# A change to a kernel

A Trainium2 kernel in Tile for eight cores. Each change is traced through the code before it is run; then its result is given, and at the end why.

## The reference

~~~python
import numpy as np
import jax
import jax.numpy as jnp
def _softmax(x, axis=-1):
    return jax.nn.softmax(x, axis=axis)
def _gelu(x):
    return jax.nn.gelu(x, approximate=True)
def _silu(x):
    return jax.nn.silu(x)
def _sigmoid(x):
    return jax.nn.sigmoid(x)
def _layernorm(x, axis=-1, eps=1e-05):
    m = jnp.mean(x, axis=axis, keepdims=True)
    v = jnp.var(x, axis=axis, keepdims=True)
    return (x - m) / jnp.sqrt(v + eps)
def _scatter_add(tgt, idx, src, axis=0):
    return tgt.at[idx].add(src)
def _segment_sum(src, seg, n):
    return jax.ops.segment_sum(src, seg, n)
kernel_name = 'mk_recurrent_d1_jaxref_r2_9a3359'
def setup_float32(seed: int=0):
    np.random.seed(seed)
    _w = jnp.asarray
    def _L0_attn_setup():
        import jax, jax.numpy as jnp
        import numpy as np
        D_MODEL = 512
        N_HEADS = 16
        D_K = D_MODEL // N_HEADS
        WINDOW = 256
        NEG_INF = -1e+30
        key = jax.random.key(0)
        ks = jax.random.split(key, 9)
        d = D_MODEL
        scale = 0.02
        return {'x': jax.random.normal(ks[0], (1, 1024, d), dtype=jnp.float32), 'Wq': jax.random.normal(ks[1], (d, d), dtype=jnp.float32) * scale, 'bq': jax.random.normal(ks[2], (d,), dtype=jnp.float32) * scale, 'Wk': jax.random.normal(ks[3], (d, d), dtype=jnp.float32) * scale, 'bk': jax.random.normal(ks[4], (d,), dtype=jnp.float32) * scale, 'Wv': jax.random.normal(ks[5], (d, d), dtype=jnp.float32) * scale, 'bv': jax.random.normal(ks[6], (d,), dtype=jnp.float32) * scale, 'Wo': jax.random.normal(ks[7], (d, d), dtype=jnp.float32) * scale, 'bo': jax.random.normal(ks[8], (d,), dtype=jnp.float32) * scale}
    _L0_attn_in = _L0_attn_setup()
    def _L0_ffn_setup():
        import jax, jax.numpy as jnp
        import numpy as np
        MAX_VAL = 100.0
        key = jax.random.key(0)
        k1, k2, k3 = jax.random.split(key, 3)
        B, S, D_IN, D_OUT = (4, 4096, 512, 512)
        x = jax.random.normal(k1, (B, S, D_IN), dtype=jnp.float32)
        weights = jax.random.normal(k2, (D_OUT, D_IN), dtype=jnp.float32)
        scale = jnp.ones((D_OUT,), dtype=jnp.float32)
        bias = jax.random.normal(k3, (D_OUT,), dtype=jnp.float32)
        return {'x': x, 'weights': weights, 'scale': scale, 'bias': bias}
    _L0_ffn_in = _L0_ffn_setup()
    _d = {'L0_attn_x': _L0_attn_in['x'], 'L0_attn_Wq': _L0_attn_in['Wq'], 'L0_attn_bq': _L0_attn_in['bq'], 'L0_attn_Wk': _L0_attn_in['Wk'], 'L0_attn_bk': _L0_attn_in['bk'], 'L0_attn_Wv': _L0_attn_in['Wv'], 'L0_attn_bv': _L0_attn_in['bv'], 'L0_attn_Wo': _L0_attn_in['Wo'], 'L0_attn_bo': _L0_attn_in['bo'], 'L0_ffn_weights': _L0_ffn_in['weights'], 'L0_ffn_scale': _L0_ffn_in['scale'], 'L0_ffn_bias': _L0_ffn_in['bias']}
    _x0 = _d['L0_attn_x']
    _d['L0_attn_x'] = jax.random.normal(jax.random.fold_in(jax.random.key(0), 1), (8, 1024, 512), dtype=_x0.dtype)
    del _x0
    return _d
def reference_float32(L0_attn_x, L0_attn_Wq, L0_attn_bq, L0_attn_Wk, L0_attn_bk, L0_attn_Wv, L0_attn_bv, L0_attn_Wo, L0_attn_bo, L0_ffn_weights, L0_ffn_scale, L0_ffn_bias):
    def _L0_attn_ref(x, Wq, bq, Wk, bk, Wv, bv, Wo, bo):
        import jax, jax.numpy as jnp
        import numpy as np
        D_MODEL = 512
        N_HEADS = 16
        D_K = D_MODEL // N_HEADS
        WINDOW = 256
        NEG_INF = -1e+30
        B, L, D = x.shape
        H, dk, W = (N_HEADS, D_K, WINDOW)
        def proj(Wm, bm):
            y = jnp.einsum('bld,ed->ble', x, Wm) + bm
            return y.reshape(B, L, H, dk).transpose(0, 2, 1, 3)
        q = proj(Wq, bq)
        k = proj(Wk, bk)
        v = proj(Wv, bv)
        scores = jnp.einsum('bhid,bhjd->bhij', q, k) / jnp.sqrt(jnp.asarray(dk, x.dtype))
        if W < L:
            im = jnp.arange(L) % W
            tile_mask = im[:, None] >= im[None, :]
            scores = jnp.where(tile_mask, scores, NEG_INF)
        probs = jax.nn.softmax(scores, axis=-1)
        attn = jnp.einsum('bhij,bhjd->bhid', probs, v)
        out = attn.transpose(0, 2, 1, 3).reshape(B, L, D)
        out = jnp.einsum('bld,ed->ble', out, Wo) + bo
        return out
    def _L0_ffn_ref(x, weights, scale, bias):
        import jax, jax.numpy as jnp
        import numpy as np
        MAX_VAL = 100.0
        w = (weights >= 0.0).astype(x.dtype) * 2.0 - 1.0
        y = jnp.einsum('bsi,oi->bso', x, w)
        y = y * scale + bias
        y = jnp.clip(y, -MAX_VAL, MAX_VAL)
        return y
    x = L0_attn_x
    xn = _layernorm(x, axis=-1)
    s = _L0_attn_ref(xn, L0_attn_Wq, L0_attn_bq, L0_attn_Wk, L0_attn_bk, L0_attn_Wv, L0_attn_bv, L0_attn_Wo, L0_attn_bo)
    g = _silu(_L0_ffn_ref(xn, L0_ffn_weights, L0_ffn_scale, L0_ffn_bias))
    x = x + s * g
    return x
_drawn_inputs = setup_float32
def setup_float32(seed=0):
    import zlib
    import numpy as np
    out = dict(_drawn_inputs(seed))
    spreads = {'L0_ffn_scale': (1.0, 0.2)}
    factors = {'L0_attn_bq': 22.212, 'L0_attn_bk': 64.0, 'L0_ffn_bias': 3.253}
    for name, (base, spread) in spreads.items():
        noise = np.random.default_rng([zlib.crc32(name.encode()), seed]).standard_normal(out[name].shape)
        drawn = base * np.exp(spread * noise) if base else spread * noise
        out[name] = jnp.asarray(drawn.astype(out[name].dtype))
    for name, factor in factors.items():
        out[name] = (out[name] * factor).astype(out[name].dtype)
    return out
def setup_inputs():
    return {k: jnp.asarray(v).astype(jnp.bfloat16) for k, v in setup_float32(0).items()}
def reference(**inputs):
    out = reference_float32(**{k: v.astype(jnp.float32) for k, v in inputs.items()})
    return jax.tree.map(lambda v: v.astype(jnp.bfloat16), out)
~~~

## The kernel

This version passes the check below.

~~~python
import numpy as np
import concourse.tile as tile
from concourse import mybir
from concourse.libnrt import PhysicalAddress, get_dma_mask_from_physical, logical_to_physical_core_id
BF = mybir.dt.bfloat16
F32 = mybir.dt.float32
ALU = mybir.AluOpType
ACT = mybir.ActivationFunctionType
SCALE = float(1.0 / np.sqrt(32.0))
POOL, SP = mybir.EngineType.Pool, mybir.EngineType.SP
def to_rank0(arm, rank=None):
    rank = arm.logical % 8 if rank is None else rank
    first = arm.logical - arm.logical % 8
    src = logical_to_physical_core_id(first + rank, arm.node_id_4, trn_type="TRN2")
    dst = logical_to_physical_core_id(first, arm.node_id_4, trn_type="TRN2")
    return PhysicalAddress.from_phys(dst), get_dma_mask_from_physical(src, dst)
def input_shard_spec():
    return {"L0_attn_x": (("core_a", "core_b", "hbm"), None, None)}
def kernel(tc, ins, outs):
    nc = tc.nc
    x = ins["L0_attn_x"]
    out = outs[0]
    Wq, Wk, Wv, Wo, Wf = "L0_attn_Wq", "L0_attn_Wk", "L0_attn_Wv", "L0_attn_Wo", "L0_ffn_weights"
    with (
        tc.sbuf_pool(name="const", bufs=1) as cp,
        tc.sbuf_pool(name="work", bufs=2) as wp,
        tc.psum_pool(name="ps_sc", bufs=3) as ps_sc,
        tc.psum_pool(name="ps_o", bufs=1) as ps_o,
        tc.psum_pool(name="ps_p", bufs=1) as ps_p,
    ):
        x_sb = cp.tile([128, 8, 512], BF, name="x_sb")
        xr = x[0].rearrange("(c b r) d -> c r b d", c=4, b=8, r=32)
        w_sb = {k: cp.tile([128, 4, 512], BF, name="w_" + k) for k in (Wq, Wk, Wv, Wf, Wo)}
        def load_x(b0, b1, engs):
            for c in range(4):
                engs[c % len(engs)].dma_start(x_sb[c * 32:(c + 1) * 32, b0:b1, :], xr[c][:, b0:b1, :])
        def load_w(key, eng, e0=0, e1=4):
            eng.dma_start(w_sb[key][:, e0:e1, :], ins[key][e0 * 128:e1 * 128, :].rearrange("(c p) d -> p c d", p=128))
        def load_row(key):
            t = cp.tile([128, 512], BF, name="r_" + key)
            nc.sync.dma_start(t[:], ins[key][None, :].broadcast_to([128, 512]))
            return t
        load_x(0, 2, (nc.sync, nc.scalar))
        load_w(Wk, nc.sync, 0, 1)
        load_w(Wq, nc.scalar, 0, 1)
        load_w(Wk, nc.sync, 1, 4)
        load_w(Wq, nc.scalar, 1, 4)
        load_w(Wv, nc.sync)
        load_x(2, 4, (nc.sync,))
        bv = load_row("L0_attn_bv")
        load_w(Wf, nc.sync)
        fb = load_row("L0_ffn_bias")
        load_w(Wo, nc.sync)
        load_x(4, 8, (nc.sync,))
        bo = load_row("L0_attn_bo")
        def load_col(key):
            t = cp.tile([128, 4], BF, name="c_" + key)
            nc.gpsimd.dma_start(t[:], ins[key].rearrange("(c p) -> p c", p=128), allow_slow_non_contiguous=True)
            return t
        ident = cp.tile([128, 128], BF, name="ident")
        nc.gpsimd.memset(ident[:], 1.0)
        nc.gpsimd.affine_select(out=ident[:], in_=ident[:], compare_op=ALU.is_equal, fill=0.0, base=0, pattern=[[-1, 128]], channel_multiplier=1)
        mhalf = cp.tile([128, 8], F32, name="mhalf")
        nc.gpsimd.memset(mhalf[:], -0.5)
        bkq = cp.tile([128, 4, 2], F32, name="bkq")
        bq = load_col("L0_attn_bq")
        bk = load_col("L0_attn_bk")
        sc_b = load_col("L0_ffn_scale")
        mask = cp.tile([128, 4, 32], BF, name="mask")
        def build_mask():
            nc.gpsimd.tensor_copy(bkq[:, :, 0], bk[:])
            nc.gpsimd.tensor_copy(bkq[:, :, 1], bq[:])
            nc.gpsimd.memset(mask[:], 1.0)
            for c in range(4):
                nc.gpsimd.affine_select(out=mask[c * 32:(c + 1) * 32], in_=mask[c * 32:(c + 1) * 32], compare_op=ALU.is_ge, fill=0.0,
                                        base=0, pattern=[[0, 4], [1, 32]], channel_multiplier=-1)
            nc.gpsimd.memset(V[:, :, :, 32:33], 1.0)
            nc.gpsimd.tensor_copy(scf[:], sc_b[:])
            nc.gpsimd.tensor_scalar(fbh[:], fb[:], 0.5, None, ALU.mult)
        maskf = mask[:].rearrange("p c r -> p (c r)")
        xn = cp.tile([128, 8, 512], BF, name="xn")
        xnT = cp.tile([128, 4, 1024], BF, name="xnT")
        WTqk = cp.tile([128, 2, 4, 512], BF, name="wT_qk")
        WT = {k: cp.tile([128, 4, 512], BF, name="wT_" + k) for k in (Wv, Wf, Wo)}
        WT[Wq] = WTqk[:, 0]
        WT[Wk] = WTqk[:, 1]
        KQT = [cp.tile([128, 2, 1024], BF, name=f"KQT{g}") for g in range(4)]
        KT = [t[:, 0] for t in KQT]
        QT = [t[:, 1] for t in KQT]
        V = cp.tile([128, 8, 16, 33], BF, name="V")
        G = cp.tile([128, 8, 512], BF, name="G")
        GB = cp.tile([128, 8, 512], BF, name="GB")
        attn = xn
        every = cp.tile([128, 8, 8, 512], BF, name="every")
        stats = cp.tile([128, 8, 6], F32, name="stats")
        mv = cp.tile([128, 8, 2], F32, name="mv")
        ve = cp.tile([128, 8], F32, name="ve")
        rstd = cp.tile([128, 8], F32, name="rstd")
        scf = cp.tile([128, 4], F32, name="scf")
        wbin = cp.tile([128, 4, 512], BF, name="wbin")
        fbh = cp.tile([128, 512], BF, name="fbh")
        def ptile(pool, shape, dt):
            if pool == "pp":
                return ps_p.tile(shape, dt, tag="pp", name="fill_pp")
            return ps_sc.tile(shape, dt, tag="sc", name="fill_sc")
        def copy(eng, dst, src):
            if eng == "A":
                nc.scalar.copy(dst, src)
            else:
                nc.vector.tensor_copy(dst, src)
        def add_col(eng, dst, src, col):
            if eng == "A":
                nc.scalar.activation(dst, src, ACT.Identity, bias=col)
            else:
                nc.vector.tensor_scalar(dst, src, col, None, ALU.add)
        def ln_bn(b):
            nc.vector.bn_stats(stats[:, b, :], x_sb[:, b, :])
        def ln_rstd(c):
            b0, b1 = 2 * c, 2 * c + 2
            for b in range(b0, b1):
                nc.vector.bn_aggr(mv[:, b, :], stats[:, b, :])
            nc.vector.tensor_scalar(ve[:, b0:b1], mv[:, b0:b1, 1], 1e-5, None, ALU.add)
            nc.gpsimd.tensor_tensor(rstd[:, b0:b1], ve[:, b0:b1], mhalf[:, b0:b1], ALU.pow)
        def ln_apply(c):
            for b in range(2 * c, 2 * c + 2):
                nc.vector.tensor_scalar(xn[:, b, :], x_sb[:, b, :], mv[:, b, 0:1], rstd[:, b:b + 1], ALU.subtract, ALU.mult)
        def warm(n):
            pt = ps_sc.tile([128, 128], BF, tag="sc", name="warm")
            for _ in range(n):
                nc.tensor.transpose(pt[:], ident[:], ident[:])
        def qk_T(ec, pool, eng):
            pt = ptile(pool, [128, 2, 4, 128], BF)
            for i, k in enumerate((Wq, Wk)):
                for dc in range(4):
                    nc.tensor.transpose(pt[:, i, dc, :], w_sb[k][:, ec, dc * 128:(dc + 1) * 128], ident[:])
            copy(eng, WTqk[:, :, :, ec * 128:(ec + 1) * 128], pt[:])
        def w_T(k, engs):
            pt = ptile("sc", [128, 4, 4, 128], BF)
            for ec in range(4):
                for dc in range(4):
                    nc.tensor.transpose(pt[:, ec, dc, :], w_sb[k][:, ec, dc * 128:(dc + 1) * 128], ident[:])
            for i in range(2):
                copy(engs[i], WT[k][:, :, i * 256:i * 256 + 256].rearrange("p d (e q) -> p e d q", e=2), pt[:, 2 * i:2 * i + 2])
        def x_T(c, pool, eng):
            pt = ptile(pool, [128, 4, 256], BF)
            for i in range(2):
                for dc in range(4):
                    nc.tensor.transpose(pt[:, dc, i * 128:(i + 1) * 128], xn[:, 2 * c + i, dc * 128:(dc + 1) * 128], ident[:])
            copy(eng, xnT[:, :, c * 256:(c + 1) * 256], pt[:])
        def proj_KQ(c, g, pool, split=False):
            t0 = c * 256
            ps = ptile(pool, [128, 2, 256], F32)
            for i, key in enumerate((Wk, Wq)):
                for dc in range(4):
                    nc.tensor.matmul(ps[:, i, :], WT[key][:, dc, g * 128:(g + 1) * 128], xnT[:, dc, t0:t0 + 256], start=dc == 0, stop=dc == 3, skip_group_check=True)
            if split:
                for i in range(2):
                    add_col("AD"[i], KQT[g][:, i, t0:t0 + 256], ps[:, i, :], bkq[:, g, i:i + 1])
            else:
                nc.vector.tensor_tensor(KQT[g][:, :, t0:t0 + 256], ps[:], bkq[:, g, :, None].broadcast_to([128, 2, 256]), ALU.add)
        def proj_V(b0, n, pool):
            ps = ptile(pool, [128, n, 512], F32)
            for i in range(n):
                for dc in range(4):
                    nc.tensor.matmul(ps[:, i, :], xnT[:, dc, (b0 + i) * 128:(b0 + i + 1) * 128], WT[Wv][:, dc, :], start=dc == 0, stop=dc == 3)
            for i in range(n):
                nc.vector.tensor_tensor(V[:, b0 + i, :, 0:32], ps[:, i, :].rearrange("p (h d) -> p h d", h=16), bv[:].rearrange("p (h d) -> p h d", h=16), ALU.add)
        gy = {}
        def proj_G(b, pool):
            ps = ptile(pool, [128, 512], F32)
            for dc in range(4):
                nc.tensor.matmul(ps[:], xnT[:, dc, b * 128:(b + 1) * 128], WT[Wf][:, dc, :], start=dc == 0, stop=dc == 3)
            y = wp.tile([128, 512], BF, name="gy")
            nc.vector.tensor_tensor(y[:], ps[:], fbh[:], ALU.add)
            gy[b] = wp.tile([128, 512], BF, name="gyc")
            nc.vector.tensor_scalar(gy[b][:], y[:], 50.0, -50.0, ALU.min, ALU.max)
        gth = {}
        def gate_a(b):
            gth[b] = wp.tile([128, 512], BF, name="gth")
            nc.scalar.activation(gth[b][:], gy[b][:], ACT.Tanh)
        def gate_b(b):
            nc.vector.scalar_tensor_tensor(G[:, b, :], gth[b][:], 1.0, gy[b][:], ALU.add, ALU.mult)
            t = wp.tile([128, 512], BF, name="gt")
            nc.gpsimd.tensor_tensor(t[:], G[:, b, :], bo[:], ALU.mult)
            nc.gpsimd.tensor_tensor(GB[:, b, :], t[:], x_sb[:, b, :], ALU.add)
        def scores(m, g, w):
            q0 = m * 256
            pairs = []
            for hp in range(2):
                sc = ps_sc.tile([128, 2, 512], F32, tag="sc", name="sc")
                pairs.append(sc)
            diag = w == m
            for k in range(2):
                kb = 2 * w + k
                qs = q0 + (128 if diag and k == 1 else 0)
                n = q0 + 256 - qs
                for h in range(4):
                    r = h * 32
                    nc.tensor.matmul(pairs[h // 2][:, h % 2, k * 256:k * 256 + n], KT[g][r:r + 32, kb * 128:(kb + 1) * 128],
                                     QT[g][r:r + 32, qs:qs + n], start=True, stop=True, skip_group_check=True)
            W = 384 if diag else 512
            pts = []
            for hp in range(2):
                pt = wp.tile([128, 2, 512], BF, name="pt", bufs=6)
                nc.scalar.activation(pt[:, :, 0:W], pairs[hp][:, :, 0:W], ACT.Exp, scale=SCALE)
                pts.append(pt)
            return pts
        def mask_diag(m, g, w, pts):
            if w != m:
                return
            for pt in pts:
                pv4 = pt[:].rearrange("p h (k c) -> p h k c", k=2)[:, :, :, 0:128]
                nc.vector.tensor_tensor(pv4, pv4, maskf[:, None, None, :].broadcast_to([128, 2, 2, 128]), ALU.mult)
        def pv(m, g, w, pts, o):
            diag = w == m
            for k in range(2):
                kb = 2 * w + k
                for qb in range(2):
                    if diag and k == 1 and qb == 0:
                        continue
                    col = k * 256 + (0 if diag and k == 1 else qb * 128)
                    for h in range(4):
                        nc.tensor.matmul(o[:, qb, h, :], pts[h // 2][:, h % 2, col:col + 128], V[:, kb, 4 * g + h, :],
                                         start=(w == 0 and k == 0 and qb == 0 and h == 0), stop=diag and k == qb, skip_group_check=True)
        def normalize(m, g, o):
            rc = wp.tile([128, 2, 4], F32, name="rc")
            nc.vector.reciprocal(rc[:], o[:, :, :, 32])
            nc.vector.tensor_tensor(attn[:, 2 * m:2 * m + 2, g * 128:(g + 1) * 128].rearrange("p q (h d) -> p q h d", h=4),
                                    o[:, :, :, 0:32], rc[:, :, :, None].broadcast_to([128, 2, 4, 32]), ALU.mult)
        mine = {}
        aTs = {}
        def attn_T(m, pool, eng):
            pt = ptile(pool, [128, 2, 4, 128], BF)
            for i in range(2):
                for ec in range(4):
                    nc.tensor.transpose(pt[:, i, ec, :], attn[:, 2 * m + i, ec * 128:(ec + 1) * 128], ident[:])
            aTs[m] = wp.tile([128, 2, 4, 128], BF, name="aT")
            copy(eng, aTs[m][:], pt[:])
        def proj_O(b, pool):
            ps = ptile(pool, [128, 512], F32)
            for ec in range(4):
                nc.tensor.matmul(ps[:], aTs[b // 2][:, b % 2, ec, :], WT[Wo][:, ec, :], start=ec == 0, stop=ec == 3)
            t1 = wp.tile([128, 512], BF, name="t1")
            nc.vector.tensor_tensor(t1[:], ps[:], G[:, b, :], ALU.mult)
            if b % 2 == 0:
                mine[b // 2] = wp.tile([128, 2, 512], BF, name="mine")
            nc.vector.tensor_tensor(mine[b // 2][:, b % 2, :], t1[:], GB[:, b, :], ALU.add)
            if b % 2 == 1:
                send(b // 2)
                store(b // 2)
        last = {}
        def last_T(g0, g1):
            pt = ptile("pp", [128, 2, g1 - g0, 128], BF)
            for i in range(2):
                for ec in range(g0, g1):
                    nc.tensor.transpose(pt[:, i, ec - g0, :], attn[:, 6 + i, ec * 128:(ec + 1) * 128], ident[:])
            if g0 == 0:
                last["aT"] = wp.tile([128, 2, 4, 128], BF, name="aT")
            nc.vector.tensor_copy(last["aT"][:, :, g0:g1, :], pt[:])
        def last_O(g0, g1):
            if g0 == 0:
                last["ps"] = ptile("sc", [128, 2, 512], F32)
            for i in range(2):
                for ec in range(g0, g1):
                    nc.tensor.matmul(last["ps"][:, i, :], last["aT"][:, i, ec, :], WT[Wo][:, ec, :], start=ec == 0, stop=ec == 3, skip_group_check=True)
        def last_out():
            ps = last["ps"]
            mine[3] = wp.tile([128, 2, 512], BF, name="mine")
            t1 = wp.tile([128, 512], BF, name="t1")
            nc.vector.tensor_tensor(t1[:], ps[:, 0, :], G[:, 6, :], ALU.mult)
            o7 = wp.tile([128, 512], BF, name="gt")
            nc.scalar.copy(o7[:], ps[:, 1, :])
            nc.vector.tensor_tensor(mine[3][:, 0, :], t1[:], GB[:, 6, :], ALU.add)
            send(3, 0)
            t2 = wp.tile([128, 512], BF, name="t1")
            nc.vector.tensor_tensor(t2[:], o7[:], G[:, 7, :], ALU.mult)
            nc.vector.tensor_tensor(mine[3][:, 1, :], t2[:], GB[:, 7, :], ALU.add)
            send(3, 1)
            store(3, 0)
            store(3, 1)
        orr = out.rearrange("n (c b r) d -> c r n b d", c=4, b=8, r=32)
        def prep_wf():
            nc.vector.tensor_scalar(wbin[:], w_sb[Wf][:], 0.0, 0.5, ALU.is_ge, ALU.subtract)
        def scale_wf(e0, e1):
            for ec in range(e0, e1):
                nc.scalar.activation(w_sb[Wf][:, ec, :], wbin[:, ec, :], ACT.Identity, scale=scf[:, ec:ec + 1])
        pre, post = {}, {}
        def P(n, f, *a):
            pre.setdefault(n, []).append((f, a))
        def S(n, f, *a):
            post.setdefault(n, []).append((f, a))
        P(0, proj_V, 0, 2, "sc")
        P(0, ln_apply, 1)
        P(0, x_T, 1, "pp", "D")
        S(0, proj_KQ, 0, 3, "pp")
        S(0, prep_wf)
        P(1, proj_KQ, 1, 0, "pp")
        S(1, proj_V, 2, 2, "sc")
        S(1, scale_wf, 0, 2)
        P(2, proj_KQ, 1, 1, "pp")
        S(2, scale_wf, 2, 4)
        S(2, w_T, Wo, "AD")
        S(2, ln_bn, 4)
        P(3, proj_KQ, 1, 2, "pp")
        S(3, ln_bn, 5)
        S(3, w_T, Wf, "AD")
        S(3, ln_rstd, 2)
        P(4, proj_KQ, 1, 3, "pp")
        S(4, attn_T, 0, "sc", "D")
        S(4, ln_apply, 2)
        P(5, proj_G, 0, "pp")
        S(5, ln_bn, 6)
        S(5, proj_G, 1, "sc")
        P(6, gate_a, 0)
        P(6, x_T, 2, "pp", "D")
        P(6, gate_b, 0)
        S(6, gate_a, 1)
        S(6, proj_O, 0, "sc")
        P(7, proj_KQ, 2, 0, "pp")
        P(7, gate_b, 1)
        S(7, ln_bn, 7)
        S(7, ln_rstd, 3)
        S(7, proj_O, 1, "sc")
        P(8, ln_apply, 3)
        P(8, proj_KQ, 2, 1, "pp")
        S(8, proj_V, 4, 2, "sc")
        P(9, x_T, 3, "pp", "D")
        S(9, proj_G, 2, "sc")
        P(10, proj_KQ, 2, 2, "pp")
        S(10, gate_a, 2)
        S(10, proj_G, 3, "sc")
        P(11, proj_KQ, 2, 3, "pp")
        S(11, gate_a, 3)
        S(11, gate_b, 2)
        S(12, gate_b, 3)
        P(13, attn_T, 1, "pp", "D")
        P(14, proj_O, 2, "pp")
        P(15, proj_O, 3, "pp")
        P(16, proj_KQ, 3, 0, "pp")
        P(17, proj_V, 6, 1, "pp")
        P(18, proj_V, 7, 1, "pp")
        P(19, proj_G, 4, "pp")
        S(20, gate_a, 4)
        P(20, proj_KQ, 3, 1, "pp")
        S(21, gate_b, 4)
        P(21, proj_G, 5, "pp")
        S(22, gate_a, 5)
        S(23, gate_b, 5)
        P(23, proj_KQ, 3, 2, "pp")
        P(25, attn_T, 2, "pp", "D")
        P(26, proj_O, 4, "pp")
        P(27, proj_KQ, 3, 3, "pp")
        P(28, proj_O, 5, "pp")
        P(30, proj_G, 6, "pp")
        S(30, gate_a, 6)
        P(32, gate_b, 6)
        P(33, proj_G, 7, "pp")
        S(33, gate_a, 7)
        P(35, gate_b, 7)
        P(38, last_T, 0, 3)
        P(39, last_O, 0, 3)
        waves = [(m, g, w) for m in range(4) for g in range(4) for w in range(m + 1)]
        otile = {}
        with (
            tc.collective(replica_groups=[list(range(8))], shared_outs=[every[:]], sems=5) as cc,
            tc.manual_schedule(engines={mybir.EngineType.PE, mybir.EngineType.DVE, mybir.EngineType.Activation}),
        ):
            def send(m, i=None):
                b0, nb = (2 * m, 2) if i is None else (2 * m + i, 1)
                src = mine[m][:, b0 - 2 * m:b0 - 2 * m + nb, :]
                for arm in tc.SwitchCoreId([POOL], n=256):
                    pa, mask = to_rank0(arm)
                    cc.remote_dma(every[:, arm.logical % 8, b0:b0 + nb, :], src, remote_sem=cc.sems[m if i is None else m + i],
                                  pid=pa.pnc, routing_id=pa.rid, dma_engine_mask=mask)
            def store(m, i=None):
                b0, nb = (2 * m, 2) if i is None else (2 * m + i, 1)
                sem = cc.sems[m if i is None else m + i]
                for arm in tc.SwitchCoreId([POOL, SP], n=256):
                    if arm.logical % 8:
                        continue
                    total = sum(to_rank0(arm, r)[1].bit_count() for r in range(8))
                    cc.wait_inc(sem, total, acquire=[every[:, :, b0:b0 + nb, :]])
                    for b in range(b0, b0 + nb):
                        for c in range(4):
                            nc.sync.dma_start(orr[c][:, :, b, :], every[c * 32:(c + 1) * 32, :, b, :])
            warm(16)
            qk_T(0, "sc", "A")
            ln_bn(0)
            ln_bn(1)
            ln_rstd(0)
            build_mask()
            warm(8)
            ln_apply(0)
            x_T(0, "pp", "D")
            qk_T(1, "sc", "A")
            proj_KQ(0, 0, "sc")
            ln_bn(2)
            proj_KQ(0, 1, "pp")
            qk_T(2, "sc", "A")
            ln_bn(3)
            ln_rstd(1)
            pts = {0: scores(*waves[0])}
            qk_T(3, "pp", "D")
            w_T(Wv, "DD")
            proj_KQ(0, 2, "pp")
            mask_diag(*waves[0], pts[0])
            for n, wv in enumerate(waves):
                m, g, w = wv
                if n + 1 < len(waves):
                    pts[n + 1] = scores(*waves[n + 1])
                for f, a in pre.get(n, []):
                    f(*a)
                if w == 0:
                    otile[g] = ps_o.tile([128, 2, 4, 33], F32, tag="o", name="o")
                pv(m, g, w, pts.pop(n), otile[g])
                if w == m:
                    normalize(m, g, otile[g])
                if n + 1 < len(waves):
                    mask_diag(*waves[n + 1], pts[n + 1])
                for f, a in post.get(n, []):
                    f(*a)
            last_T(3, 4)
            last_O(3, 4)
            last_out()
~~~

## The check

Each version is built for the chip and then run in the instruction-level simulator with its race detector on. The run must end, and the outputs must be finite and agree with the reference within bounds. A version can fail by a data race, a semaphore race, a deadlock, NaN or inf, wrong values, a read of memory that it has not written, or a refusal by the build. The simulator fills memory that was never written with NaN and refuses most reads of bytes that still belong to an earlier tile. Tile gives a tile its slot at its first write; tiles of one tag take their slots in the order in which the code first writes them, while other ready work may be reordered; a deadlock over slots is found when the kernel is built.

## Change 1, to the kernel above

~~~diff
--- before.py
+++ after.py
@@ -97,7 +97,7 @@
         ve = cp.tile([128, 8], F32, name="ve")
         rstd = cp.tile([128, 8], F32, name="rstd")
         scf = cp.tile([128, 4], F32, name="scf")
-        wbin = cp.tile([128, 4, 512], BF, name="wbin")
+        wbin = w_sb[Wf]
         fbh = cp.tile([128, 512], BF, name="fbh")
         def ptile(pool, shape, dt):
             if pool == "pp":
@@ -170,7 +170,7 @@
             ps = ptile(pool, [128, 512], F32)
             for dc in range(4):
                 nc.tensor.matmul(ps[:], xnT[:, dc, b * 128:(b + 1) * 128], WT[Wf][:, dc, :], start=dc == 0, stop=dc == 3)
-            y = wp.tile([128, 512], BF, name="gy")
+            y = wp.tile([128, 512], BF, name="gy", bufs=1)
             nc.vector.tensor_tensor(y[:], ps[:], fbh[:], ALU.add)
             gy[b] = wp.tile([128, 512], BF, name="gyc")
             nc.vector.tensor_scalar(gy[b][:], y[:], 50.0, -50.0, ALU.min, ALU.max)
@@ -183,101 +183,105 @@
             t = wp.tile([128, 512], BF, name="gt")
             nc.gpsimd.tensor_tensor(t[:], G[:, b, :], bo[:], ALU.mult)
             nc.gpsimd.tensor_tensor(GB[:, b, :], t[:], x_sb[:, b, :], ALU.add)
-        def scores(m, g, w):
-            q0 = m * 256
+        units = [[0, 1], [2, 3], [4, 5], [6], [7]]
+        def unit_waves(qbs):
+            if len(qbs) == 2:
+                m = qbs[0]
+                full = [[(2 * w, m, 2), (2 * w + 1, m, 2)] for w in range(m // 2)]
+                return full + [[(m, m, 2), (m + 1, m + 1, 1)]]
+            q = qbs[0]
+            return [[(kb, q, 1) for kb in range(0, 4)], [(kb, q, 1) for kb in range(4, q + 1)]]
+        waves = []
+        for u, qbs in enumerate(units):
+            for g in range(4):
+                ws = unit_waves(qbs)
+                for i, segs in enumerate(ws):
+                    waves.append((u, g, segs, i == 0, i == len(ws) - 1))
+        def width(segs):
+            return 128 * sum(n for _, _, n in segs)
+        def scores(u, g, segs, first, final):
             pairs = []
             for hp in range(2):
                 sc = ps_sc.tile([128, 2, 512], F32, tag="sc", name="sc")
                 pairs.append(sc)
-            diag = w == m
-            for k in range(2):
-                kb = 2 * w + k
-                qs = q0 + (128 if diag and k == 1 else 0)
-                n = q0 + 256 - qs
+            col = 0
+            for kb, q, n in segs:
                 for h in range(4):
                     r = h * 32
-                    nc.tensor.matmul(pairs[h // 2][:, h % 2, k * 256:k * 256 + n], KT[g][r:r + 32, kb * 128:(kb + 1) * 128],
-                                     QT[g][r:r + 32, qs:qs + n], start=True, stop=True, skip_group_check=True)
-            W = 384 if diag else 512
+                    nc.tensor.matmul(pairs[h // 2][:, h % 2, col:col + n * 128], KT[g][r:r + 32, kb * 128:(kb + 1) * 128],
+                                     QT[g][r:r + 32, q * 128:(q + n) * 128], start=True, stop=True, skip_group_check=True)
+                col += n * 128
             pts = []
             for hp in range(2):
                 pt = wp.tile([128, 2, 512], BF, name="pt", bufs=6)
-                nc.scalar.activation(pt[:, :, 0:W], pairs[hp][:, :, 0:W], ACT.Exp, scale=SCALE)
+                nc.scalar.activation(pt[:, :, 0:col], pairs[hp][:, :, 0:col], ACT.Exp, scale=SCALE)
                 pts.append(pt)
             return pts
-        def mask_diag(m, g, w, pts):
-            if w != m:
+        def mask_diag(u, g, segs, first, final, pts):
+            if not final:
                 return
             for pt in pts:
-                pv4 = pt[:].rearrange("p h (k c) -> p h k c", k=2)[:, :, :, 0:128]
-                nc.vector.tensor_tensor(pv4, pv4, maskf[:, None, None, :].broadcast_to([128, 2, 2, 128]), ALU.mult)
-        def pv(m, g, w, pts, o):
-            diag = w == m
-            for k in range(2):
-                kb = 2 * w + k
-                for qb in range(2):
-                    if diag and k == 1 and qb == 0:
-                        continue
-                    col = k * 256 + (0 if diag and k == 1 else qb * 128)
+                if len(units[u]) == 2:
+                    pv4 = pt[:].rearrange("p h (k c) -> p h k c", k=2)[:, :, :, 0:128]
+                    nc.vector.tensor_tensor(pv4, pv4, maskf[:, None, None, :].broadcast_to([128, 2, 2, 128]), ALU.mult)
+                else:
+                    c1 = width(segs)
+                    pv3 = pt[:, :, c1 - 128:c1]
+                    nc.vector.tensor_tensor(pv3, pv3, maskf[:, None, :].broadcast_to([128, 2, 128]), ALU.mult)
+        def pv(u, g, segs, first, final, pts, o):
+            col = 0
+            for si, (kb, q, n) in enumerate(segs):
+                for j in range(n):
                     for h in range(4):
-                        nc.tensor.matmul(o[:, qb, h, :], pts[h // 2][:, h % 2, col:col + 128], V[:, kb, 4 * g + h, :],
-                                         start=(w == 0 and k == 0 and qb == 0 and h == 0), stop=diag and k == qb, skip_group_check=True)
-        def normalize(m, g, o):
+                        nc.tensor.matmul(o[:, q + j - units[u][0], h, :], pts[h // 2][:, h % 2, col:col + 128], V[:, kb, 4 * g + h, :],
+                                         start=first and si == 0 and j == 0 and h == 0, stop=final and kb == q + j, skip_group_check=True)
+                    col += 128
+        def normalize(u, g, o):
+            nb, b0 = len(units[u]), units[u][0]
             rc = wp.tile([128, 2, 4], F32, name="rc")
-            nc.vector.reciprocal(rc[:], o[:, :, :, 32])
-            nc.vector.tensor_tensor(attn[:, 2 * m:2 * m + 2, g * 128:(g + 1) * 128].rearrange("p q (h d) -> p q h d", h=4),
-                                    o[:, :, :, 0:32], rc[:, :, :, None].broadcast_to([128, 2, 4, 32]), ALU.mult)
+            nc.vector.reciprocal(rc[:, 0:nb], o[:, 0:nb, :, 32])
+            nc.vector.tensor_tensor(attn[:, b0:b0 + nb, g * 128:(g + 1) * 128].rearrange("p q (h d) -> p q h d", h=4),
+                                    o[:, 0:nb, :, 0:32], rc[:, 0:nb, :, None].broadcast_to([128, nb, 4, 32]), ALU.mult)
         mine = {}
         aTs = {}
-        def attn_T(m, pool, eng):
-            pt = ptile(pool, [128, 2, 4, 128], BF)
-            for i in range(2):
+        def attn_T(b0, nb, pool, eng):
+            pt = ptile(pool, [128, nb, 4, 128], BF)
+            for i in range(nb):
                 for ec in range(4):
-                    nc.tensor.transpose(pt[:, i, ec, :], attn[:, 2 * m + i, ec * 128:(ec + 1) * 128], ident[:])
-            aTs[m] = wp.tile([128, 2, 4, 128], BF, name="aT")
-            copy(eng, aTs[m][:], pt[:])
+                    nc.tensor.transpose(pt[:, i, ec, :], attn[:, b0 + i, ec * 128:(ec + 1) * 128], ident[:])
+            aT = wp.tile([128, 2, 4, 128], BF, name="aT")
+            copy(eng, aT[:, 0:nb], pt[:])
+            for i in range(nb):
+                aTs[b0 + i] = aT[:, i]
         def proj_O(b, pool):
             ps = ptile(pool, [128, 512], F32)
             for ec in range(4):
-                nc.tensor.matmul(ps[:], aTs[b // 2][:, b % 2, ec, :], WT[Wo][:, ec, :], start=ec == 0, stop=ec == 3)
+                nc.tensor.matmul(ps[:], aTs[b][:, ec, :], WT[Wo][:, ec, :], start=ec == 0, stop=ec == 3)
+            finish(b, ps)
+        def finish(b, ps):
+            u = [b in qbs for qbs in units].index(True)
+            b0, nb = units[u][0], len(units[u])
             t1 = wp.tile([128, 512], BF, name="t1")
             nc.vector.tensor_tensor(t1[:], ps[:], G[:, b, :], ALU.mult)
-            if b % 2 == 0:
-                mine[b // 2] = wp.tile([128, 2, 512], BF, name="mine")
-            nc.vector.tensor_tensor(mine[b // 2][:, b % 2, :], t1[:], GB[:, b, :], ALU.add)
-            if b % 2 == 1:
-                send(b // 2)
-                store(b // 2)
+            if b == b0:
+                mine[u] = wp.tile([128, nb, 512], BF, name=f"mine{nb}")
+            nc.vector.tensor_tensor(mine[u][:, b - b0, :], t1[:], GB[:, b, :], ALU.add)
+            if b == units[u][-1]:
+                send(u)
+                store(u)
         last = {}
         def last_T(g0, g1):
-            pt = ptile("pp", [128, 2, g1 - g0, 128], BF)
-            for i in range(2):
-                for ec in range(g0, g1):
-                    nc.tensor.transpose(pt[:, i, ec - g0, :], attn[:, 6 + i, ec * 128:(ec + 1) * 128], ident[:])
+            pt = ptile("pp", [128, g1 - g0, 128], BF)
+            for ec in range(g0, g1):
+                nc.tensor.transpose(pt[:, ec - g0, :], attn[:, 7, ec * 128:(ec + 1) * 128], ident[:])
             if g0 == 0:
-                last["aT"] = wp.tile([128, 2, 4, 128], BF, name="aT")
-            nc.vector.tensor_copy(last["aT"][:, :, g0:g1, :], pt[:])
+                last["aT"] = wp.tile([128, 4, 128], BF, name="aTl")
+            nc.vector.tensor_copy(last["aT"][:, g0:g1, :], pt[:])
         def last_O(g0, g1):
             if g0 == 0:
-                last["ps"] = ptile("sc", [128, 2, 512], F32)
-            for i in range(2):
-                for ec in range(g0, g1):
-                    nc.tensor.matmul(last["ps"][:, i, :], last["aT"][:, i, ec, :], WT[Wo][:, ec, :], start=ec == 0, stop=ec == 3, skip_group_check=True)
-        def last_out():
-            ps = last["ps"]
-            mine[3] = wp.tile([128, 2, 512], BF, name="mine")
-            t1 = wp.tile([128, 512], BF, name="t1")
-            nc.vector.tensor_tensor(t1[:], ps[:, 0, :], G[:, 6, :], ALU.mult)
-            o7 = wp.tile([128, 512], BF, name="gt")
-            nc.scalar.copy(o7[:], ps[:, 1, :])
-            nc.vector.tensor_tensor(mine[3][:, 0, :], t1[:], GB[:, 6, :], ALU.add)
-            send(3, 0)
-            t2 = wp.tile([128, 512], BF, name="t1")
-            nc.vector.tensor_tensor(t2[:], o7[:], G[:, 7, :], ALU.mult)
-            nc.vector.tensor_tensor(mine[3][:, 1, :], t2[:], GB[:, 7, :], ALU.add)
-            send(3, 1)
-            store(3, 0)
-            store(3, 1)
+                last["ps"] = ptile("sc", [128, 512], F32)
+            for ec in range(g0, g1):
+                nc.tensor.matmul(last["ps"][:], last["aT"][:, ec, :], WT[Wo][:, ec, :], start=ec == 0, stop=ec == 3, skip_group_check=True)
         orr = out.rearrange("n (c b r) d -> c r n b d", c=4, b=8, r=32)
         def prep_wf():
             nc.vector.tensor_scalar(wbin[:], w_sb[Wf][:], 0.0, 0.5, ALU.is_ge, ALU.subtract)
@@ -306,7 +310,7 @@
         S(3, w_T, Wf, "AD")
         S(3, ln_rstd, 2)
         P(4, proj_KQ, 1, 3, "pp")
-        S(4, attn_T, 0, "sc", "D")
+        S(4, attn_T, 0, 2, "sc", "D")
         S(4, ln_apply, 2)
         P(5, proj_G, 0, "pp")
         S(5, ln_bn, 6)
@@ -333,7 +337,7 @@
         S(11, gate_a, 3)
         S(11, gate_b, 2)
         S(12, gate_b, 3)
-        P(13, attn_T, 1, "pp", "D")
+        P(13, attn_T, 2, 2, "pp", "D")
         P(14, proj_O, 2, "pp")
         P(15, proj_O, 3, "pp")
         P(16, proj_KQ, 3, 0, "pp")
@@ -347,39 +351,38 @@
         S(22, gate_a, 5)
         S(23, gate_b, 5)
         P(23, proj_KQ, 3, 2, "pp")
-        P(25, attn_T, 2, "pp", "D")
+        P(25, attn_T, 4, 2, "pp", "D")
         P(26, proj_O, 4, "pp")
         P(27, proj_KQ, 3, 3, "pp")
         P(28, proj_O, 5, "pp")
-        P(30, proj_G, 6, "pp")
-        S(30, gate_a, 6)
-        P(32, gate_b, 6)
-        P(33, proj_G, 7, "pp")
-        S(33, gate_a, 7)
-        P(35, gate_b, 7)
-        P(38, last_T, 0, 3)
-        P(39, last_O, 0, 3)
-        waves = [(m, g, w) for m in range(4) for g in range(4) for w in range(m + 1)]
+        P(29, proj_G, 6, "pp")
+        S(29, gate_a, 6)
+        P(31, gate_b, 6)
+        P(31, proj_G, 7, "pp")
+        S(31, gate_a, 7)
+        P(33, gate_b, 7)
+        P(33, attn_T, 6, 1, "pp", "D")
+        P(35, proj_O, 6, "pp")
+        P(37, last_T, 0, 3)
+        S(38, last_O, 0, 3)
         otile = {}
         with (
             tc.collective(replica_groups=[list(range(8))], shared_outs=[every[:]], sems=5) as cc,
             tc.manual_schedule(engines={mybir.EngineType.PE, mybir.EngineType.DVE, mybir.EngineType.Activation}),
         ):
-            def send(m, i=None):
-                b0, nb = (2 * m, 2) if i is None else (2 * m + i, 1)
-                src = mine[m][:, b0 - 2 * m:b0 - 2 * m + nb, :]
+            def send(u):
+                b0, nb = units[u][0], len(units[u])
                 for arm in tc.SwitchCoreId([POOL], n=256):
                     pa, mask = to_rank0(arm)
-                    cc.remote_dma(every[:, arm.logical % 8, b0:b0 + nb, :], src, remote_sem=cc.sems[m if i is None else m + i],
+                    cc.remote_dma(every[:, arm.logical % 8, b0:b0 + nb, :], mine[u][:], remote_sem=cc.sems[u],
                                   pid=pa.pnc, routing_id=pa.rid, dma_engine_mask=mask)
-            def store(m, i=None):
-                b0, nb = (2 * m, 2) if i is None else (2 * m + i, 1)
-                sem = cc.sems[m if i is None else m + i]
+            def store(u):
+                b0, nb = units[u][0], len(units[u])
                 for arm in tc.SwitchCoreId([POOL, SP], n=256):
                     if arm.logical % 8:
                         continue
                     total = sum(to_rank0(arm, r)[1].bit_count() for r in range(8))
-                    cc.wait_inc(sem, total, acquire=[every[:, :, b0:b0 + nb, :]])
+                    cc.wait_inc(cc.sems[u], total, acquire=[every[:, :, b0:b0 + nb, :]])
                     for b in range(b0, b0 + nb):
                         for c in range(4):
                             nc.sync.dma_start(orr[c][:, :, b, :], every[c * 32:(c + 1) * 32, :, b, :])
@@ -405,20 +408,20 @@
             proj_KQ(0, 2, "pp")
             mask_diag(*waves[0], pts[0])
             for n, wv in enumerate(waves):
-                m, g, w = wv
+                u, g, segs, first, final = wv
                 if n + 1 < len(waves):
                     pts[n + 1] = scores(*waves[n + 1])
                 for f, a in pre.get(n, []):
                     f(*a)
-                if w == 0:
+                if first:
                     otile[g] = ps_o.tile([128, 2, 4, 33], F32, tag="o", name="o")
-                pv(m, g, w, pts.pop(n), otile[g])
-                if w == m:
-                    normalize(m, g, otile[g])
+                pv(*wv, pts.pop(n), otile[g])
+                if final:
+                    normalize(u, g, otile[g])
                 if n + 1 < len(waves):
                     mask_diag(*waves[n + 1], pts[n + 1])
                 for f, a in post.get(n, []):
                     f(*a)
             last_T(3, 4)
             last_O(3, 4)
-            last_out()
+            finish(7, last["ps"])
~~~

### Trace

1. The diff, hunk by hunk.
 - `wbin = w_sb[Wf]`: the binarised weights share the raw weight's buffer, and a 4 KiB per partition tile goes.
 - `name="gy", bufs=1`: that tag drops to one slot.
 - `units`, `unit_waves`, `waves`, `width`: the fourth pair of query blocks splits into [6] and [7].
 - `scores`, `mask_diag`, `pv`, `normalize`: rewritten over segments (kb, q, n). They touch tags "sc", "pt", "o", "rc" and the buffer `attn`.
 - `attn_T(b0, nb, ...)`, `proj_O`, `finish`: per-block `aTs`, and tags `mine2` and `mine1`.
 - `last_T`, `last_O`: block 7 only, with new tag `aTl`; `last_out` is removed.
 - Schedule: new slots for `proj_G` 6 and 7, their gates, `attn_T` 6, `proj_O` 6, `last_T` at P(37) and `last_O` at S(38).
 - `send(u)`, `store(u)`: `cc.sems[u]`, u from 0 to 4.
 - Main loop: unpacks `wv`, and ends with `finish(7, last["ps"])`.

2. In-place weights. `prep_wf` reads and writes the same elements of `w_sb[Wf]`, then `scale_wf` does so per `ec`. The Trainium skill warns of partial overlap when both read ports are used. Here source and destination are the same addresses, so each port writes only what it has read itself. `w_T(Wf)` comes at S(3), after `scale_wf, 2, 4` at S(2). No reader needs the raw weights later, so the alias holds.

3. `gy` with one slot. Each y is written by `tensor_tensor` and read by the next `tensor_scalar`, both on the vector queue. The next y's write waits on that read's release; no later instruction reads y.

4. Wave numbers. Unit 0 has 1 wave per g: 0..3. Unit 1 (m=2) has 2: 4..11. Unit 2 (m=4) has 3: 12..23. Unit 3, [6], has kb 0..3 then 4..6: two per g, 24..31. Unit 4, [7], has kb 0..3 then 4..7: 32..39. The total is 40, as before, but the finishing waves of the last units move. In unit 4, g0 owns 32 and 33, g1 owns 34 and 35, g2 owns 36 and 37, g3 owns 38 and 39.

5. Scores in PSUM. A wave has two tiles of [128, 2, 512] F32, two banks each. Head h writes bank h%2 of pair h//2, so each of the four row tiles has its own bank on every segment. Single-block segments fill 0:128, 128:256, 256:384 and 384:512; for [6] the last wave is 384 wide. `pairs[hp][:, :, 0:col]` reads exactly the written columns. Can two row tiles hit one bank? The `h // 2`, `h % 2` indexing rules it out.

6. Mask and `pv`. For a pair the diagonal segments lie at 0:128 and 256:384, which `pv4` selects. For [6], c1 = 384 and kb 6 is at 256:384; for [7], c1 = 512 and kb 7 is at 384:512. In `pv`, `start` is true once per (u, g), on the first matmul of the first wave. That clears the bits of the bank holding o (264 fp32 = 1056 bytes); the other columns find clear bits and overwrite, later waves add. For single blocks o[:, 1] is never written, and `normalize` reads only `0:nb`.

7. Supply of K, Q and V for blocks 6 and 7. `scores(24)` is issued at n=23 before its pre list; `proj_KQ(3, 0)` ran at 16. Wave 26 is issued at 25, with g1 from 20. Wave 28 is issued at 27 before that pre list, with g2 from 23. Wave 30 is issued at 29, with g3 from 27. V blocks 6 and 7 are made at 17 and 18. All precede their reads.

8. `attn_T` timing. Question: is each group normalised before it is transposed? Unit 0 ends at wave 3 and is transposed at S(4). Unit 1 ends at 11, transposed at P(13). Unit 2 ends at 23, transposed at P(25). Unit 3 ends at 31, transposed at P(33). These four are in order.

9. `last_T, 0, 3` at P(37). It runs `for ec in range(g0, g1)`, reading `attn[:, 7, ec * 128:(ec + 1) * 128]` for ec = 0, 1, 2. Column group ec=2 is 256:384, written by `normalize(4, 2, o)`. By step 4 that is wave 37, whose tuple has `final` true. In the loop, `for f, a in pre.get(n, [])` comes before `pv(*wv, ...)` and `if final: normalize(...)`. So at n=37 the transpose of ec=2 is issued before g2's second `pv` and before its normalisation. Formerly the slot was P(38) and g2 ended at 35, so it was safe.

10. Does something later repair it? Dependencies follow the code's order: the transpose reads, and `normalize` writes afterwards as a write after read. `last["aT"][:, 2]` is filled by the copy at P(37) and never refilled; `last_T(3, 4)` covers ec=3 alone. `last_O(0, 3)` at S(38) uses the stale slice.

11. What are the stale bytes? `attn = xn`, and `ln_apply(3)` at P(8) wrote `xn[:, 7, :]`. The bytes are written and finite, and belong to the same live tile, so neither NaN nor an uninitialised read arises. No race arises either, since the read and the later write are ordered. Block 7 of every core thus projects 128 columns of layer-normed x (unit spread) in place of heads 8 to 11. With Wo at 0.02, the stale term is about 0.02·√128 ≈ 0.23 in s, and g multiplies it with values of order ten or more. One eighth of the output rows is badly off.

12. Remaining places. PSUM at the end: `scores(39)` at n=38 takes two "sc" slots, and `last["ps"]` takes the third after older exps release it; no later `scores` waits. G 6 is done at P(31) before `proj_O` 6 at P(35), and G 7 at P(33) before `finish(7)`. Semaphores: units 0..4 use sems 0..4, each waited once for the sum of mask bits. `mine[u][:]` is [128, nb, 512], matching `every[:, r, b0:b0+nb, :]`. Space: `mine1` and `aTl` add 2 KiB each; `wbin` frees 4 KiB and `gy` 1 KiB, so the sum falls.

13. Weighing. Build, slots, semaphores and bounds show no fault. The one fault found is certain on every schedule: `last_T` at P(37) takes group 2 of block 7 one wave too early and sends xn through Wo. The forecast is a run that ends with finite outputs that disagree with the reference in block 7.

Verdict before the run: it gives wrong values (chance of passing: 3 in 100).

### Result

The version gave wrong values.

~~~text
AssertionError: relative error 1.248154e+00 > 2e-2
assert 1.2481539330792817 < 0.02
~~~

## Trying a fix

Step 9 found it: the relative error 1.248154e+00 against 2e-2 comes from `P(37, last_T, 0, 3)`, set by the change, which reads group 2 before wave 37 normalises it. Slot 38 is the first pre slot after that, and `S(38, last_O, 0, 3)` still follows it.

~~~diff
--- before.py
+++ after.py
@@ -364,5 +364,5 @@
         P(33, attn_T, 6, 1, "pp", "D")
         P(35, proj_O, 6, "pp")
-        P(37, last_T, 0, 3)
+        P(38, last_T, 0, 3)
         S(38, last_O, 0, 3)
         otile = {}
~~~

At n=38 groups 0 to 2 of block 7 are normalised by waves 33, 35 and 37, so the transposes read finished attention. The tile counts, tags and space stay as they were; the "pp" slot was last used by `proj_O` 6 at P(35), and `last_O` runs later in the same iteration. The rest is a second value fault hidden by the large error, for which a recount of the segments, masks and slots gives no sign. Chance of passing: 95 in 100.

The patched version passed the check.

The pass confirms that moving the `last_T` slot removes the wrong values; the patched version was not run on a chip. It is a cure: the transpose now reads finished data, and no other line differs. It gives up only the one-slot advance of `last_T, 0, 3`. `S(37, last_T, 0, 3)` would also do, since the post list runs after `normalize`.

## Why change 1 failed

The deciding rule comes from the code and from how Tile builds dependencies: they follow the written order, so a read written before its producer takes the old bytes and the later write waits for it. Before the change, group 2 ended at wave 35 and the transpose stood at P(38), which kept the order. A chip would execute the same order and also give wrong values (not run).

The trace in hindsight. Step 9 decided it, with the wave count of step 4. Steps 10 and 11 correctly ruled out a later refill and explained why the stale bytes are finite. The recount agrees: 4 + 8 + 12 + 8 + 8 = 40 waves, and 0.02·√128 is about 0.23.

The patched version keeps the rest of the change, so under the check its pass covers the aliased `wbin`, the single `gy` slot, the segment widths and the five semaphores together. It settles nothing about those on a chip. The trace named no second fault, and the run showed none.

To carry over. When a change renumbers waves and moves hand-placed work, list for each moved reader the wave that finishes its last input, and check whether the slot runs before or after that wave's write. Be most careful where the buffer is reused, as with `attn = xn`, because the early read then meets old finite data: it gives no NaN and no refused read, and only the comparison of values shows it.
